# Reordered opening of the sandwich kernel: split row-line semaphore, narrower waits on the first scores, projections issued one at a time, half of the first layernorm on Pool

A Trainium2 kernel in raw Bass, reviewed for correctness before it was run.

## The reference

~~~python
import numpy as np
import jax
import jax.numpy as jnp
def _softmax(x, axis=-1):
    return jax.nn.softmax(x, axis=axis)
def _gelu(x):
    return jax.nn.gelu(x, approximate=True)
def _silu(x):
    return jax.nn.silu(x)
def _sigmoid(x):
    return jax.nn.sigmoid(x)
def _layernorm(x, axis=-1, eps=1e-05):
    m = jnp.mean(x, axis=axis, keepdims=True)
    v = jnp.var(x, axis=axis, keepdims=True)
    return (x - m) / jnp.sqrt(v + eps)
def _scatter_add(tgt, idx, src, axis=0):
    return tgt.at[idx].add(src)
def _segment_sum(src, seg, n):
    return jax.ops.segment_sum(src, seg, n)
kernel_name = 'mk_sandwich_d1_jaxref_r4_83e46d'
def setup_inputs(seed: int=0):
    np.random.seed(seed)
    _w = jnp.asarray
    def _L0_attn_setup():
        import jax, jax.numpy as jnp
        import numpy as np
        D_MODEL = 256
        NUM_HEADS = 16
        HEAD_DIM = D_MODEL // NUM_HEADS
        key = jax.random.key(seed)
        ks = jax.random.split(key, 5)
        B, S = (1, 1024)
        scale = 0.02
        return {'x': jax.random.normal(ks[0], (B, S, D_MODEL), dtype=jnp.float32), 'w_q': jax.random.normal(ks[1], (D_MODEL, D_MODEL), dtype=jnp.float32) * scale, 'w_k': jax.random.normal(ks[2], (D_MODEL, D_MODEL), dtype=jnp.float32) * scale, 'w_v': jax.random.normal(ks[3], (D_MODEL, D_MODEL), dtype=jnp.float32) * scale, 'w_o': jax.random.normal(ks[4], (D_MODEL, D_MODEL), dtype=jnp.float32) * scale}
    _L0_attn_in = _L0_attn_setup()
    def _L0_ffn_setup():
        import jax, jax.numpy as jnp
        import numpy as np
        DIM = 256
        def _reference_tuple_inner(x, W_r, W_k, W_v, mu_r, mu_k):
            B, T, C = x.shape
            x_prev = jnp.concatenate([jnp.zeros((B, 1, C), x.dtype), x[:, :-1, :]], axis=1)
            xr = mu_r * x + (1.0 - mu_r) * x_prev
            xk = mu_k * x + (1.0 - mu_k) * x_prev
            r = jax.nn.sigmoid(jnp.einsum('btc,dc->btd', xr, W_r))
            k = jnp.einsum('btc,dc->btd', xk, W_k)
            k_act = jnp.square(jax.nn.relu(k))
            out = r * jnp.einsum('btc,dc->btd', k_act, W_v)
            new_state = x[:, -1, :]
            return (out, new_state)
        key = jax.random.key(seed)
        ks = jax.random.split(key, 6)
        B, T, C = (8, 512, DIM)
        x = jax.random.normal(ks[0], (B, T, C), dtype=jnp.float32)
        s = 1.0 / np.sqrt(C)
        W_r = jax.random.uniform(ks[1], (C, C), jnp.float32, -s, s)
        W_k = jax.random.uniform(ks[2], (C, C), jnp.float32, -s, s)
        W_v = jax.random.uniform(ks[3], (C, C), jnp.float32, -s, s)
        mu_r = jax.random.uniform(ks[4], (C,), jnp.float32)
        mu_k = jax.random.uniform(ks[5], (C,), jnp.float32)
        return {'x': x, 'W_r': W_r, 'W_k': W_k, 'W_v': W_v, 'mu_r': mu_r, 'mu_k': mu_k}
    _L0_ffn_in = _L0_ffn_setup()
    _d = {'L0_attn_x': _L0_attn_in['x'], 'L0_attn_w_q': _L0_attn_in['w_q'], 'L0_attn_w_k': _L0_attn_in['w_k'], 'L0_attn_w_v': _L0_attn_in['w_v'], 'L0_attn_w_o': _L0_attn_in['w_o'], 'L0_ffn_W_r': _L0_ffn_in['W_r'], 'L0_ffn_W_k': _L0_ffn_in['W_k'], 'L0_ffn_W_v': _L0_ffn_in['W_v'], 'L0_ffn_mu_r': _L0_ffn_in['mu_r'], 'L0_ffn_mu_k': _L0_ffn_in['mu_k']}
    _x0 = _d['L0_attn_x']
    _d['L0_attn_x'] = jax.random.normal(jax.random.fold_in(jax.random.key(seed), 1), (8, 1024, 256), dtype=_x0.dtype)
    del _x0
    return _d
def reference(L0_attn_x, L0_attn_w_q, L0_attn_w_k, L0_attn_w_v, L0_attn_w_o, L0_ffn_W_r, L0_ffn_W_k, L0_ffn_W_v, L0_ffn_mu_r, L0_ffn_mu_k):
    def _L0_attn_ref(x, w_q, w_k, w_v, w_o):
        import jax, jax.numpy as jnp
        import numpy as np
        D_MODEL = 256
        NUM_HEADS = 16
        HEAD_DIM = D_MODEL // NUM_HEADS
        B, S, _ = x.shape
        q = x @ w_q.T
        k = x @ w_k.T
        v = x @ w_v.T
        q = q.reshape(B, S, NUM_HEADS, HEAD_DIM)
        k = k.reshape(B, S, NUM_HEADS, HEAD_DIM)
        v = v.reshape(B, S, NUM_HEADS, HEAD_DIM)
        scale = HEAD_DIM ** (-0.5)
        scores = jnp.einsum('bqhd,bkhd->bhqk', q, k) * scale
        weights = jax.nn.softmax(scores, axis=-1)
        out = jnp.einsum('bhqk,bkhd->bqhd', weights, v)
        concat = out.reshape(B, S, D_MODEL)
        return concat @ w_o.T
    def _L0_ffn_ref(x, W_r, W_k, W_v, mu_r, mu_k):
        import jax, jax.numpy as jnp
        import numpy as np
        DIM = 256
        def _reference_tuple_inner(x, W_r, W_k, W_v, mu_r, mu_k):
            B, T, C = x.shape
            x_prev = jnp.concatenate([jnp.zeros((B, 1, C), x.dtype), x[:, :-1, :]], axis=1)
            xr = mu_r * x + (1.0 - mu_r) * x_prev
            xk = mu_k * x + (1.0 - mu_k) * x_prev
            r = jax.nn.sigmoid(jnp.einsum('btc,dc->btd', xr, W_r))
            k = jnp.einsum('btc,dc->btd', xk, W_k)
            k_act = jnp.square(jax.nn.relu(k))
            out = r * jnp.einsum('btc,dc->btd', k_act, W_v)
            new_state = x[:, -1, :]
            return (out, new_state)
        return _reference_tuple_inner(x, W_r, W_k, W_v, mu_r, mu_k)[0]
    x = L0_attn_x
    x = x + _layernorm(_L0_attn_ref(_layernorm(x, axis=-1), L0_attn_w_q, L0_attn_w_k, L0_attn_w_v, L0_attn_w_o), axis=-1)
    x = x + _layernorm(_L0_ffn_ref(_layernorm(x, axis=-1), L0_ffn_W_r, L0_ffn_W_k, L0_ffn_W_v, L0_ffn_mu_r, L0_ffn_mu_k), axis=-1)
    return x
_drawn_inputs = setup_inputs
def setup_inputs(seed=0):
    import zlib
    import numpy as np
    out = dict(_drawn_inputs(seed))
    spreads = {}
    factors = {}
    for name, (base, spread) in spreads.items():
        noise = np.random.default_rng([zlib.crc32(name.encode()), seed]).standard_normal(out[name].shape)
        drawn = base * np.exp(spread * noise) if base else spread * noise
        out[name] = jnp.asarray(drawn.astype(out[name].dtype))
    for name, factor in factors.items():
        out[name] = (out[name] * factor).astype(out[name].dtype)
    return out
~~~

## The kernel before

This version passed the check below.

Parts that the change does not touch are left out, as marked.

~~~python
from contextlib import ExitStack
import collections
import itertools
import concourse.bass as bass
import numpy as np
from concourse import mybir
F32 = mybir.dt.float32
F32R = mybir.dt.float32r
BF16 = mybir.dt.bfloat16
I32 = mybir.dt.int32
ALU = mybir.AluOpType
ACT = mybir.ActivationFunctionType
AX = mybir.AxisListType
B, S, D, H = 8, 1024, 256, 16
EPS = 1e-5
SCALE = 0.25
RANGE = 40.0
TERMS = ((0, 0), (0, 1), (1, 0))
REST = "rest"
Q_RUNS = ((0, 0, 2), (2, 1, 1))
K_RUNS = ((0, 0, 1), (1, 0, 2))
ROWS, SHIFT = 50, 48
W_NAMES = ("wq", "wk", "wv", "wo", "wkf", "wvf", "wr")
class Engine:
    def __init__(self, sem):
        self.sem, self.n, self.queue = sem, 0, []
    def op(self, fn, *waits):
        self.n += 1
        self.queue.append((fn, waits, self.sem, 1))
        return (self.sem, self.n)
    def last(self):
        return (self.sem, self.n)
    def quiet(self, fn, *waits):
        self.queue.append((fn, waits, None, 0))
    def dma(self, fn, counter, *waits):
        counter[1] += 16
        self.queue.append((fn, waits, counter[0], 16))
        return (counter[0], counter[1])
def sandwich_kernel(nc, x, wpack, consts, out):
    with ExitStack() as ctx:
        def sb(name, shape, dt=F32):
            return ctx.enter_context(nc.sbuf_tensor(name, shape, dt))
        def sem(name):
            return ctx.enter_context(nc.semaphore(name))
        WH = sb("WH", [128, 7, 2, 256], F32R)
        WL = sb("WL", [128, 7, 2, 256], F32R)
# ... lines 47 to 54 left out
        A = sb("A", [128, 1024])
        Bf = [sb(f"B{i}", [128, 1024], F32R) for i in range(2)]
        C = [sb(f"C{i}", [128, 1024], F32R) for i in range(2)]
        Z = sb("Z", [128, 2, 516])
        CC = sb("CC", [128, 2, 16, 32])
        On = sb("On", [128, 512])
        T = [sb(f"T{i}", [128, 512]) for i in range(2)]
# ... lines 62 to 65 left out
        QS = [sb(f"QS{i}", [128, 2, 1024], F32R) for i in range(4)]
        KS = [sb(f"KS{i}", [128, 2, 1024], F32R) for i in range(4)]
        PT = [sb(f"PT{i}", [128, 4, 512]) for i in range(2)]
        V = [sb(f"V{i}", [128, 8, 16, 17]) for i in range(2)]
# ... lines 70 to 82 left out
        PS = [ctx.enter_context(nc.psum_tensor(f"S{i}", [128, 2, 512], F32)) for i in range(2)]
        PO = ctx.enter_context(nc.psum_tensor("O", [128, 512], F32))
        PM = [ctx.enter_context(nc.psum_tensor(f"M{i}", [128, 512], F32)) for i in range(3)]
        pe, act, dve, pool = (Engine(sem(f"s_{n}")) for n in ("pe", "act", "dve", "pool"))
        sp = Engine(None)
        s_const = [sem("s_const"), 0]
        s_w = [[sem(f"s_w{i}"), 0] for i in range(4)]
        s_xa = [[sem(f"s_xa{i}"), 0] for i in range(2)]
        s_xb = [[sem(f"s_xb{i}"), 0] for i in range(2)]
        s_out = [[sem(f"s_out{i}"), 0] for i in range(2)]
        s_qk = [[sem(f"s_qk{i}"), 0] for i in range(4)]
        s_first = [[sem(f"s_first{i}"), 0] for i in range(10)]
        s_rows, s_wide = [sem("s_rows"), 0], [sem("s_wide"), 0]
        s_scr = [[sem(f"s_scr{i}"), 0] for i in range(3)]
        scr = nc.dram_tensor("scr", [2, 16, 2, 16, 1024], F32, kind="Internal").ap()
        stored, scr_read = {}, {}
        g_pe, g_dve, g_sp = sem("g_pe"), sem("g_dve"), sem("g_sp")
        state = {"xA_read": None, "qk_read": None, "ln1": {}}
        x_here = {}
        def load_xa(b):
            for g in range(2):
                x_here[b, g] = sp.dma(lambda e, g=g: e.dma_start(
                    xA[:, 4 * g:4 * g + 4, :], x[b, g * 512:g * 512 + 512, :].rearrange("(t p) c -> p t c", p=128)),
                    s_xa[g], state["xA_read"])
        stage = {}
        xb_flat = [xB[i][:, :, :].rearrange("p t c -> p (t c)") for i in range(2)]
        def load_weights(eng, dst, *names):
            n, k = W_NAMES.index(names[0]), len(names)
            tok = eng.dma(lambda e: e.dma_start(dst[:, 0:512 * k], wpack[:, 512 * n:512 * (n + k)]), s_w[n // 2])
# ... lines 112 to 114 left out
        wide = CC[:, :, :, :].rearrange("p m y r -> p (m y r)")
        wide_here = act.dma(lambda e: e.dma_start(wide, wpack[:, 3588:4612]), s_wide)
        load_weights(act, A, "wq", "wk")
        sp.dma(lambda e: e.dma_start(ident[:, :], consts[:, 0:128]), s_const)
        sp.dma(lambda e: e.dma_start(mask[:, :], consts[:, 128:256]), s_const)
        c_here = sp.dma(lambda e: e.dma_start(mu[:, :], wpack[:, 3584:3588]), s_const)
        pool.op(lambda e: e.memset(ones[:, :], 1.0))
        half_set = pool.op(lambda e: e.memset(half[:, :], -0.5))
        lines = [pool.op(lambda e, i=i: e.memset(PT[i][0:2, :, :], 1.0 - i)) for i in range(2)]
        load_weights(sp, xb_flat[0], "wv", "wo")
        load_weights(sp, xb_flat[1], "wkf", "wvf")
        load_weights(sp, T[0], "wr")
        for qd, i, a in itertools.product(range(4), range(2), range(2)):
            rows_all = sp.dma(lambda e, a=a, i=i, dst=(KS, QS)[i][qd]: e.dma_start(
                dst[64 * a + SHIFT:64 * a + SHIFT + 2, :, :].bitcast(F32).rearrange("s p n -> s (p n)"),
                PT[i][0:2, :, :].rearrange("s j n -> s (j n)")), s_rows, *lines)
        on_set = dve.op(lambda e: e.memset(On[:, :], 1.0))
        def keep_warm(n):
            for i in range(n):
                tk["On_read"] = pe.op(lambda e: e.matmul(PS[1][:, 0, :], On[:, 0:128], On[:, :], start=True, stop=True),
                                      on_set)
        for i in range(2):
            v_ones = dve.op(lambda e, i=i: e.memset(V[i][:, :, :, 16:17], 1.0))
        tk = {"acc_free": dve.op(lambda e: e.memset(PO[:, :], 1.0))}
        bank_free, freed_at = [[], [], []], [-9, -9, -9]
        waiting = []
        tile, took, now = [[], []], [0.0, 0.0], [None, None]
        step_now = [-9]
        resting = []
        class Block:
            cost, banks = 2, 1
            def __init__(self, chain, half, ready, done, queued=(), tokens=None):
                self.chain, self.half, self.ready, self.done = chain, half, ready, done
                self.seen, self.queued, self.tokens = None, queued, tokens
        class Turn:
            cost, banks = 1, 1
            def __init__(self, chain, src, ready, done, tokens=None):
                self.chain, self.src, self.ready, self.done = chain, src, ready, done
                self.seen, self.queued, self.tokens = None, (), tokens
        def until_rest(work):
            for said in work or ():
                if said == REST:
# ... lines 157 to 160 left out
        def free_bank(k, d):
            bank_free[k] = [d]
            freed_at[k], freed_as[k] = step_now[0], next(freed)
        def choose(age):
            behind = set()
            banks = [k for k in range(3) if bank_free[k] is not None and step_now[0] >= freed_at[k] + age]
            banks.sort(key=lambda k: freed_as[k])
            for block in waiting:
                if block.chain not in behind and block.seen is not None and step_now[0] >= block.seen + age \
                        and len(banks) >= block.banks and all(key in tk for key in block.queued):
                    if isinstance(block, Turn) and now[0] is not None and now[0].tokens == block.tokens is not None:
                        return None
                    waiting.remove(block)
                    block.bank = banks[:block.banks]
                    block.waits = [(*block.ready(), *bank_free[k]) for k in block.bank]
                    for k in block.bank:
                        bank_free[k] = None
                    return block
                behind.add(block.chain)
            return None
        def queue(ops, *waits):
            return [(cost, fn, waits if k == 0 else ()) for k, (cost, fn) in enumerate(ops)]
        def turn(block):
            k, = block.bank
            for t in range(4):
                fn = lambda e, t=t: e.transpose(PM[k][:, t * 128:t * 128 + 128], block.src(t), ident[:, :])
                if t < 3:
                    pe.quiet(fn, *(block.waits[0] if t == 0 else ()))
                else:
                    p = pe.op(fn)
            until_rest(block.done(k, PM[k], p))
        def begin(age, turns):
# ... lines 193 to 198 left out
            if now[0] is not None:
                tile[0] = queue(now[0].half(PM[now[0].bank[0]], 0), *now[0].waits[0])
            if now[1] is not None:
                tile[1] = queue(now[1].half(PM[now[1].bank[0]], 1), now[1].token)
            return bool(tile[0] or tile[1])
        def emit(limit0, limit1, ends):
            while True:
# ... lines 206 to 208 left out
                a = min(able, key=lambda a: took[a])
                cost, fn, waits = tile[a].pop(0)
                took[a] += cost
                if tile[a]:
                    pe.quiet(fn, *waits)
                else:
                    ends[a] = pe.op(fn, *waits)
        def step_part(age, turns):
            fresh = not (tile[0] or tile[1])
# ... lines 218 to 229 left out
        def pump(left, age=1, between=None):
            for block in waiting:
                if block.seen is None and block.ready() is not None:
                    block.seen = step_now[0]
            need = sum(block.cost for block in waiting) + bool(tile[0] or tile[1])
            doubled[0] = not doubled[0] and need > left and step_now[0] % 32 > 9
            turns = []
# ... lines 237 to 240 left out
            for block in turns:
                turn(block)
        def run_all():
            while waiting or tile[0] or tile[1] or now[0] or resting:
                pump(0, 0)
                again, resting[:] = resting[:], []
# ... lines 247 to 250 left out
        def feature_half(name, mt, moving):
            n = W_NAMES.index(name)
            def half(m, a):
                rows, out = rows_of(a), []
                for k, (c, (i, j)) in enumerate(itertools.product(range(2), TERMS)):
# ... lines 256 to 260 left out
        def token_half(name, still):
            n = W_NAMES.index(name)
            def half(m, a):
                rows, out = rows_of(a), []
                for k, (t, c, (i, j)) in enumerate(itertools.product(range(2), range(2), TERMS)):
# ... lines 266 to 279 left out
        def side():
            return dve if copier[0] == "act" else pool
        def copy(dst, src, *waits):
            if copier[0] == "act":
                return act.op(lambda e: e.activation(dst, src, ACT.Copy), *waits)
            return dve.op(lambda e: e.tensor_copy(dst, src), *waits)
        v_ready = {}
        v_read = {}
# ... lines 288 to 292 left out
        ln1_r = {}
        def ln1_stats(b, g):
            ts = range(4 * g, 4 * g + 4)
            toks = [dve.op(lambda e, t=t: e.bn_stats(st[:, t, :], xA[:, t, :]), x_here[b, g]) for t in ts]
            for t, k in zip(ts, toks):
                d = dve.op(lambda e, t=t: e.bn_aggr(mv[:, t, :], st[:, t, :]), k)
            cols = slice(4 * g, 4 * g + 4)
            p = pool.op(lambda e, cols=cols: e.tensor_scalar(ve[:, cols], mv[:, cols, 1], EPS, None, ALU.add),
                        d)
            ln1_r[g] = pool.op(lambda e, cols=cols: e.tensor_tensor(rs1[:, cols], ve[:, cols], half[:, cols],
                                                                    ALU.pow), p, half_set)
        def ln1_norm(b, g):
            for t in range(4 * g, 4 * g + 4):
                d = dve.op(lambda e, t=t: e.tensor_scalar(xA[:, t, :], xA[:, t, :], mv[:, t, 0:1],
                                                          rs1[:, t:t + 1], ALU.subtract, ALU.mult), ln1_r[g])
            state["ln1"][b, g] = d
        def p_turn(b, g, c):
            def ready():
                return (state["ln1"][b, g], c_here) if (b, g) in state["ln1"] else None
            def done(k, m, p):
                cols = slice(g * 512, g * 512 + 512)
                state["xA_read"] = p
                d = copy(xnT[0][:, c, cols], m[:, :], p, state["qk_read"])
# ... lines 316 to 325 left out
        def p_qk(b, i, mt, n):
            cols = slice(n * 512, n * 512 + 512)
            def done(k, m, p):
                state["qk_read"] = p
                u = i if b else next(sent) % 3
# ... lines 331 to 338 left out
                part_read[u] = [tok]
                stored[b, mt, i, n] = tok
            return Block("ahead", feature_half(("wq", "wk")[i], mt, lambda j, c, rows: xnT[j][rows, c, cols]),
                         xnt_of(b, n, "wk"), done, tokens=n)
        def p_v(b, g):
            def still(i, c, t, rows):
                return xnT[i][rows, c, (2 * g + t) * 128:(2 * g + t) * 128 + 128]
            def done(k, m, p):
                d = copy(
                    V[b % 2][:, 2 * g:2 * g + 2, :, 0:16],
                    m[:, :].rearrange("p (t h r) -> p t h r", t=2, h=16), p, v_read.get(b - 2), v_ones)
                free_bank(k, d)
                v_ready[b, g] = d
                if meanwhile:
                    meanwhile.pop(0)()
                state["qk_read"] = p
            return Block("ahead", token_half("wv", still), xnt_of(b, g // 2, "wv"), done, tokens=g // 2)
        def p_direct(i, p, n):
            cols, dst = slice(n * 512, n * 512 + 512), (QS, KS)[i][0]
            def done(k, m, tok):
                state["qk_read"] = tk["B_read"] = tok
                for a in range(2):
                    rows = slice(64 * a, 64 * a + SHIFT)
                    if n:
                        h = dve.op(lambda e, rows=rows: e.tensor_copy(dst[rows, p, cols], m[rows, :]), tok)
                    else:
                        h = act.op(lambda e, rows=rows: e.activation(dst[rows, p, cols], m[rows, :], ACT.Copy), tok)
                for a in range(2):
                    rows = slice(64 * a + 32 * i, 64 * a + 32 * i + 16)
                    d = dve.op(lambda e, rows=rows: e.tensor_tensor(dst[rows, p, cols], m[rows, :],
                                                                    dst[rows, p, cols].bitcast(F32), ALU.subtract), h)
                free_bank(k, d)
                here.setdefault((0, 0, i, n), []).append(d)
                if meanwhile:
                    meanwhile.pop(0)()
            def half(m, a):
                rows, out = rows_of(a), []
                for k, (c, (j, l)) in enumerate(itertools.product(range(2), TERMS)):
                    still = Bf[j][rows, 512 * i + 256 * c + 128 * p:512 * i + 256 * c + 128 * p + 128]
                    out.append((.216, lambda e, k=k, still=still, v=xnT[l][rows, c, cols]: e.matmul(
                        m[:, :], still, v, start=(a != 1 and k == 0), stop=(a != 0 and k == 5))))
                return out
            return Block("ahead", half, xnt_of(0, n, "wide"), done, tokens=n)
        meanwhile = []
        def spread(b, qd, tensors=(0, 1), halves=(0, 1), counter=None):
            counter = counter or s_qk[qd]
            cols = slice(512 * halves[0], 512 * halves[-1] + 512)
            for i in tensors:
                dst, runs = ((QS, Q_RUNS), (KS, K_RUNS))[i]
                waits = [stored[b, qd // 2, i, n] for n in halves] + [quad_done.get((b - 1, qd)), rows_all]
                for a, (slot, j, n) in itertools.product(range(2), runs):
                    tok = sp.dma(lambda e, i=i, dst=dst, a=a, slot=slot, j=j, n=n: e.dma_start(
                        dst[qd][64 * a + 16 * slot:64 * a + 16 * (slot + n), :, cols].bitcast(F32),
                        scr[i, 4 * qd + a:4 * qd + 4:2, j:j + n, :, cols].rearrange("h j r n -> (j r) h n")),
                        counter, *waits)
            for i, n in itertools.product(tensors, halves):
                here[b, qd, i, n] = [tok]
            scr_read[qd // 2] = (scr_read.get(qd // 2, []) + [tok])[-2:]
        C16 = sb("C16", [16, 2, 128])
        R16 = sb("R16", [16, 2, 128])
        gen = [0]
        last_exp = {}
        def maxima(b, qd, hf):
            n = gen[0]
            gen[0] += 1
            exps = list(last_exp.values())
            all_here = here[b, qd, 0, hf] + here[b, qd, 1, 0] + here[b, qd, 1, 1]
            def on_pe(e):
                for w_ in exps + all_here + [rows_all]:
                    e.wait_ge(w_[0], w_[1])
                for u in range(16):
                    a, p, qt = u // 8, u // 4 % 2, 4 * hf + u % 4
                    rows = slice(64 * a, 64 * a + SHIFT)
                    if u >= 2:
                        e.wait_ge(g_dve, 19 * n + u - 1)
                    for kh in range(2):
                        ins = e.matmul(PS[u % 2][:, kh, :], QS[qd][rows, p, qt * 128:qt * 128 + 128],
                                       KS[qd][rows, p, kh * 512:kh * 512 + 512], start=True, stop=True)
                    ins.then_inc(g_pe, 1)
                e.wait_ge(g_dve, 19 * n + 16)
# ... lines 419 to 431 left out
                    e.wait_ge(g_sp, 128 * n)
                e.tensor_scalar(tmp[:, 0, :], PS[0][0:16, 0, 0:128], -1.0, None, ALU.mult).then_inc(g_dve, 1)
                e.wait_ge(g_dve, 19 * n + 17)
                e.tensor_copy(rows[:, 0, :].bitcast(F32R), tmp[:, 0, :]).then_inc(g_dve, 1)
                e.wait_ge(g_dve, 19 * n + 18)
                e.tensor_tensor(rows[:, 1, :].bitcast(F32R), tmp[:, 0, :], rows[:, 0, :], ALU.subtract)\
                    .then_inc(g_dve, 1)
            def on_sp(e):
                e.wait_ge(g_dve, 19 * n + 19)
                e.wait_ge(rows_all[0], rows_all[1])
                for a, p, t in itertools.product(range(2), range(2), range(2)):
                    at, row = 64 * a + SHIFT + t, 8 * a + 4 * p
                    e.dma_start(QS[qd][at:at + 1, p, 512 * hf:512 * hf + 512].bitcast(F32)
                                .rearrange("a (q n) -> a q n", n=128), rows[row:row + 4, t, :]).then_inc(g_sp, 16)
            pe.queue.append((on_pe, "if", None, 0))
            dve.queue.append((on_dve, "if", None, 0))
            sp.queue.append((on_sp, "if", None, 0))
        exp_of, pv_of, s_of = {}, {}, {}
        steps = [(b, qd, hf, kt) for b in range(B) for hf in range(2) for qd in range(4) for kt in range(8)]
        def scores(i, *pairs):
            b, qd, hf, kt = steps[i]
            if kt == 0 and 0 in pairs:
                maxima(b, qd, hf)
            for p in pairs:
                waits = [rows_all, *here[b, qd, 0, hf], *here[b, qd, 1, kt // 4]]
                if (i - 1, p) in exp_of:
                    waits.append(exp_of[i - 1, p])
                for a in range(2):
                    rows = slice(64 * a, 64 * a + ROWS)
                    fn = lambda e, p=p, a=a, rows=rows: e.matmul(
                        PS[p][:, a, :], KS[qd][rows, p, kt * 128:kt * 128 + 128],
                        QS[qd][rows, p, hf * 512:hf * 512 + 512], start=True, stop=True)
                    if a == 0:
                        pe.quiet(fn, *waits)
                    else:
                        s_of[i, p] = pe.op(fn)
                e_fn = lambda e, p=p: e.activation(PT[i % 2][:, 2 * p:2 * p + 2, :], PS[p][:, :, :], ACT.Exp,
                                                   scale=SCALE)
                exp_of[i, p] = act.op(e_fn, s_of[i, p], pv_of.get(i - 2))
                last_exp[p] = exp_of[i, p]
        def values(i):
            b, qd, hf, kt = steps[i]
            g = i // 8
            waits = [exp_of[i, 0], exp_of[i, 1], v_ready[b, kt // 2]]
            if kt == 0:
                waits.append(tk["acc_free"])
            for j in range(4):
                fn = lambda e, j=j: e.matmul(PO[32 * j:32 * j + 17, :], V[b % 2][:, kt, 4 * qd + j, :],
                                             PT[i % 2][:, j, :], start=(kt == 0), stop=(kt == 7))
                if j < 3:
                    pe.quiet(fn, *waits)
                    waits = []
                else:
# ... lines 485 to 562 left out
        def norm_stats(g, src, *ready):
# ... lines 564 to 569 left out
            return r, d
        def normed(n, dst, src, *waits):
            return dve.op(lambda e: e.tensor_scalar(dst, src, mvh[:, n, 0:1], rsh[:, n:n + 1],
                                                    ALU.subtract, ALU.mult), *waits)
        def o_y(u, g):
            hf = u % 2
            def done(k, m, p):
                tk["cT_read"] = p
                r, d0 = norm_stats(g, lambda t: m[:, t * 256:t * 256 + 256], p)
# ... lines 579 to 605 left out
        def o_z(u, c):
            def done(k, m, p):
                d = copy(Z[:, c, 1:513], m[:, :], p, tk.get("Z_read"), *(part_read[2] if u == 0 else ()))
                free_bank(k, d)
# ... lines 610 to 656 left out
        def last_mix(u, c):
            def mixed(c, out, col, *waits):
                diff = lent_last[c][1]
                return dve.op(lambda e: e.scalar_tensor_tensor(
                    out=out, in0=diff[:, :], scalar=mu[:, col + c:col + c + 1], in1=Z[:, c, 0:512],
                    op0=ALU.mult, op1=ALU.add), *waits)
            def lower(dst, src, cols, hi):
                return dve.op(lambda e: e.tensor_tensor(dst[1][:, cols], src, dst[0][:, cols].bitcast(F32),
                                                        ALU.subtract), hi)
# ... lines 666 to 682 left out
        def o_k(u, mt):
            def done(k, m, p):
                k1, r, f1 = borrow()
                if u == 2 * B - 1:
# ... lines 687 to 723 left out
        def o_r(u, g):
            def done(k, m, p):
                tk["B_read"] = p
                sg = sig_of(u, g)
# ... lines 728 to 741 left out
        def o_v(u, g):
            b, hf = u // 2, u % 2
            def done(k, m, p):
                tk["C_read"] = p
                cols = slice(g * 512, g * 512 + 512)
# ... lines 747 to 760 left out
                if u == 2 * B - 1:
                    out_done[hf] = sp.dma(lambda e: e.dma_start(
                        out[b, hf * 512 + g * 256:hf * 512 + g * 256 + 256, :].rearrange("(t p) c -> p t c", p=128),
                        xB[hf][:, ts, :]), s_out[hf], q)
                elif g == 1:
                    out_done[hf] = sp.dma(lambda e: e.dma_start(
                        out[b, hf * 512:hf * 512 + 512, :].rearrange("(t p) c -> p t c", p=128),
                        xB[hf][:, :, :]), s_out[hf], tk["added", hf], q)
                tk["added", hf] = q
            def still(i, c, t, rows):
                return C[i][rows, c * 512 + (2 * g + t) * 128:c * 512 + (2 * g + t) * 128 + 128]
            return Block("behind", token_half("wvf", still), have(("kact", u, 0), ("kact", u, 1), more=("wvf",)), done,
                         (("sig", u, g),))
        FIRST = "Q00 K00 V2 K01 V3 Q10 K10 K11 Q01 Q11"
        EVEN = "W3 T00 T01 y0 y1 Q00 K00 T10 T11 z0 z1 k0 k1 r0 r1 v0 v1 Q01 K01"
        ODD = "y0 y1 z0 z1 k0 k1 r0 r1 v0 v1 Q10 K10 Q11 K11 V0 V1 V2"
        LN1_AT = (2, 6, 13, 16)
        SPREAD_AT = (12, 18, 26)
        FIRST_SPREADS = {3: [(1, (0, 1), (0,))], 6: [(1, (1,), (1,))], 7: [(2, (0, 1), (0,))], 8: [(2, (1,), (1,))],
                         10: [(3, (0, 1), (0,)), (3, (1,), (1,))], 16: [(qd, (0,), (1,)) for qd in range(4)]}
        def block(b, u, word):
            at = [int(d) for d in word[1:]]
            if word[0] == "W":
                if b == 1:
                    return
                b, word = b - 1, "V"
            if word[0] in "TQKVDE":
                if b == B:
                    return
                waiting.append(p_turn(b, *at) if word[0] == "T" else p_v(b, *at) if word[0] == "V" else
                               p_direct("DE".index(word[0]), *at) if word[0] in "DE" else
                               p_qk(b, "QK".index(word[0]), *at))
                if waiting[-1].ready() is not None:
                    waiting[-1].seen = step_now[0] - 1
            elif u >= 0:
                waiting.append({"y": o_y, "z": o_z, "k": o_k, "r": o_r, "v": o_v}[word[0]](u, *at))
        def split_weights(names):
            for name in names:
                n = W_NAMES.index(name)
                src, here = stage[name]
                hi = WH[:, n, :, :].rearrange("p a b -> p (a b)")
                lo = WL[:, n, :, :].rearrange("p a b -> p (a b)")
                if name == "wvf":
                    d = dve.op(lambda e, src=src: e.tensor_scalar(src, src, 0.5, None, ALU.mult), here)
                    d = copy(hi, src, d)
                else:
                    d = copy(hi, src, here)
                split_of[name] = dve.op(lambda e, lo=lo, src=src, hi=hi: e.tensor_tensor(lo, src, hi.bitcast(F32),
                                                                                      ALU.subtract), d)
        def run(words):
            for word in words.split():
                block(0, 0, word)
            run_all()
        split_of = {}
        m0, m1 = PS[0][:, 0, 0:256], PS[0][:, 1, 0:256]
        keep_warm(3)
        for n, m in ((0, m0), (1, m1)):
            for t in range(2):
                for k in range(2):
                    wt = stage[("wq", "wk")[n]][0][:, k * 256 + t * 128:k * 256 + t * 128 + 128]
                    fn = lambda e, m=m, t=t, k=k, wt=wt: e.matmul(m[:, t * 128:t * 128 + 128], wt, wt,
                                                                  start=(k == 0), stop=(k == 1))
                    grams = pe.op(fn, stage["wq"][1])
        keep_warm(2)
        ln1_stats(0, 0)
        ln1_norm(0, 0)
        for i in range(2):
            cols = slice(512 * i, 512 * i + 512)
            d = copy(Bf[0][:, cols], wide[:, cols], wide_here)
            split_of["wide"] = tk["CC_read"] = dve.op(lambda e, cols=cols: e.tensor_tensor(
                Bf[1][:, cols], wide[:, cols], Bf[0][:, cols].bitcast(F32), ALU.subtract), d)
        run("T00 T01")
        keep_warm(2)
        ln1_stats(0, 1)
        ks, temp, fs = borrow()
        gram = temp[:, 0:256]
        for t in range(2):
            d = dve.op(lambda e, t=t: e.tensor_tensor(gram[:, t * 128:t * 128 + 128],
                                                      m0[:, t * 128:t * 128 + 128], mask[:, :], ALU.mult),
                       grams, c_here, *fs)
        d = dve.op(lambda e: e.tensor_tensor(temp[:, 256:512], m1, gram, ALU.mult), d)
        gram_set = dve.op(lambda e: e.tensor_reduce(gsm[:, 0:2], temp[:, 256:512].rearrange("p (t n) -> p t n", t=2),
                                                    AX.X, ALU.add), d)
        scratch_free[ks] = [gram_set]
        flagging = [gram_set]
        def sum_heads():
            p = pe.op(lambda e: e.matmul(m0[:, 0:2], mask[:, :], gsm[:, 0:2], start=True, stop=True), *flagging)
            lim = (RANGE / (SCALE * D)) ** 2
            flagging[:] = [dve.op(lambda e: e.tensor_scalar(gsm[:, 2:4], m0[:, 0:2], lim, None, ALU.is_lt), p)]
        def sum_all():
            p = pe.op(lambda e: e.matmul(m1[0:1, 0:2], ones[:, :], gsm[:, 2:4], start=True, stop=True),
                      *flagging, half_set)
            d = dve.op(lambda e: e.tensor_reduce(gsm[0:1, 4:5], m1[0:1, 0:2], AX.X, ALU.add), p)
            flagging[:] = [dve.op(lambda e: e.tensor_scalar(flag[0:1, 0:1], gsm[0:1, 4:5], 255.5, None, ALU.is_lt),
                                  d)]
        meanwhile[:] = [lambda: ln1_norm(0, 1), lambda: (split_weights(["wv"]), sum_heads(), keep_warm(1)),
                       lambda: (keep_warm(2), sum_all()), lambda: None, lambda: split_weights(["wq", "wk"])]
        run("D00 E00 D10 E10 T10 T11 V0 V1 E01 E11")
        flagged, = flagging
        load_xa(1)
        scores(0, 0, 1)
        copier[0] = "dve"
        for u in range(2 * B):
            b, hf = u // 2, u % 2
            if u == 0:
                for word in FIRST.split():
                    block(0, -1, word)
            for word in (EVEN, ODD)[hf].split():
                block(b + 1, u - 1, word)
            for s in range(32):
                i = step_now[0] = 32 * u + s
                nxt = i + 1 < len(steps)
                if nxt:
                    scores(i + 1, 0)
                if s == 12:
                    load_xb(u)
                rested, resting[:] = resting[:], []
                age = 2 if b + 1 == B and s < (5 if hf else 20) else 1
                pump(0 if u == 0 and s < 9 else 32 - s, age, (lambda: scores(i + 1, 1)) if nxt else None)
                values(i)
                go = 2
                for work in rested[:go]:
                    until_rest(work)
                resting[:0] = rested[go:]
                if u == 0 and 7 <= s < 11:
                    split_weights([("wr", "wo", "wkf", "wvf")[s - 7]])
                if u == 0:
                    for work in FIRST_SPREADS.get(s, ()):
                        spread(0, *work, s_first.pop())
                if u == 0 and s in (2, 3, 4, 5):
                    (ln1_stats, ln1_norm)[s % 2](1, s // 2 - 1)
                if b + 2 < B and (hf, s) == (0, 20):
                    load_xa(b + 2)
                if hf == 1 and s in LN1_AT and b + 2 < B:
                    k = LN1_AT.index(s)
                    (ln1_stats, ln1_norm)[k % 2](b + 2, k // 2)
                if b + 1 < B and hf == 1 and s in SPREAD_AT:
                    spread(b + 1, SPREAD_AT.index(s))
            if b + 1 < B and hf == 1:
                spread(b + 1, 3)
        copier[0] = "act"
        run_all()
        def rest_no_more():
            while resting:
                again, resting[:] = resting[:], []
                for work in again:
                    until_rest(work)
        idle = xA[:, 0:2, :].rearrange("p t c -> p (t c)")
        for word in "3 y0 y1 8 z0 z1 5 k0 k1 r0 r1 v0 v1".split():
            if word.isdigit():
                for k in range(int(word)):
                    pe.quiet(lambda e: e.matmul(PS[1][:, 0, :], ident[:, :], idle, start=True, stop=True),
                             *exp_of.values(), state["ln1"][B - 1, 0])
                continue
            if word not in ("y1", "v1"):
                rest_no_more()
            block(B, 2 * B - 1, word)
            waiting[-1].seen = step_now[0]
            piece = choose(0)
            if isinstance(piece, Turn):
                turn(piece)
                continue
            m = PM[piece.bank[0]]
            ops = piece.half(m, 2)
            for k, (_, fn) in enumerate(ops):
                if k + 1 < len(ops):
                    pe.quiet(fn, *(piece.waits[0] if k == 0 else ()))
                else:
                    p = pe.op(fn)
            until_rest(piece.done(piece.bank[0], m, p))
        rest_no_more()
        program = ctx.enter_context(nc.Block())
        def play(e, eng):
            reg = None
            waited = {}
            for fn, waits, sm, by in eng.queue:
                if isinstance(waits, str):
                    if reg is None:
                        e.wait_ge(flagged[0], flagged[1])
# ... lines 940 to 975 left out
def kernel(**inputs):
# ... lines 977 to 995 left out
    args = [nc.dram_tensor(n, a.shape, _mybir.dt.from_np(a.dtype), kind="ExternalInput").ap()
            for n, a in arrays.items()]
    args.append(nc.dram_tensor("out_dram", (B, S, D), _mybir.dt.float32, kind="ExternalOutput").ap())
# ... lines 999 to 1002 left out
~~~

## The change

The change shortens the time before the first attention scores. The constant rows of quad 0 get their own semaphore, so the first scores need not wait for the row DMAs of quads 1 to 3, and each head pair waits only for its own projections. The opening blocks are issued in an explicit order by `alone`, with the range check slotted between them. The second half of the first layernorm moves to Pool, and V0 and V1 are pushed behind the first scores.

~~~diff
--- before.py
+++ after.py
@@ -91,9 +91,9 @@
         s_xb = [[sem(f"s_xb{i}"), 0] for i in range(2)]
         s_out = [[sem(f"s_out{i}"), 0] for i in range(2)]
         s_qk = [[sem(f"s_qk{i}"), 0] for i in range(4)]
         s_first = [[sem(f"s_first{i}"), 0] for i in range(10)]
-        s_rows, s_wide = [sem("s_rows"), 0], [sem("s_wide"), 0]
+        s_rows, s_rows0, s_wide = [sem("s_rows"), 0], [sem("s_rows0"), 0], [sem("s_wide"), 0]
         s_scr = [[sem(f"s_scr{i}"), 0] for i in range(3)]
         scr = nc.dram_tensor("scr", [2, 16, 2, 16, 1024], F32, kind="Internal").ap()
         stored, scr_read = {}, {}
         g_pe, g_dve, g_sp = sem("g_pe"), sem("g_dve"), sem("g_sp")
@@ -123,12 +123,15 @@
         lines = [pool.op(lambda e, i=i: e.memset(PT[i][0:2, :, :], 1.0 - i)) for i in range(2)]
         load_weights(sp, xb_flat[0], "wv", "wo")
         load_weights(sp, xb_flat[1], "wkf", "wvf")
         load_weights(sp, T[0], "wr")
+        rows_of_quad = [None, None]
         for qd, i, a in itertools.product(range(4), range(2), range(2)):
-            rows_all = sp.dma(lambda e, a=a, i=i, dst=(KS, QS)[i][qd]: e.dma_start(
+            tok = sp.dma(lambda e, a=a, i=i, dst=(KS, QS)[i][qd]: e.dma_start(
                 dst[64 * a + SHIFT:64 * a + SHIFT + 2, :, :].bitcast(F32).rearrange("s p n -> s (p n)"),
-                PT[i][0:2, :, :].rearrange("s j n -> s (j n)")), s_rows, *lines)
+                PT[i][0:2, :, :].rearrange("s j n -> s (j n)")), s_rows if qd else s_rows0, *lines)
+            rows_of_quad[min(qd, 1)] = tok
+        rows_all = rows_of_quad[1]
         on_set = dve.op(lambda e: e.memset(On[:, :], 1.0))
         def keep_warm(n):
             for i in range(n):
                 tk["On_read"] = pe.op(lambda e: e.matmul(PS[1][:, 0, :], On[:, 0:128], On[:, :], start=True, stop=True),
@@ -300,11 +303,11 @@
             p = pool.op(lambda e, cols=cols: e.tensor_scalar(ve[:, cols], mv[:, cols, 1], EPS, None, ALU.add),
                         d)
             ln1_r[g] = pool.op(lambda e, cols=cols: e.tensor_tensor(rs1[:, cols], ve[:, cols], half[:, cols],
                                                                     ALU.pow), p, half_set)
-        def ln1_norm(b, g):
+        def ln1_norm(b, g, eng=dve):
             for t in range(4 * g, 4 * g + 4):
-                d = dve.op(lambda e, t=t: e.tensor_scalar(xA[:, t, :], xA[:, t, :], mv[:, t, 0:1],
+                d = eng.op(lambda e, t=t: e.tensor_scalar(xA[:, t, :], xA[:, t, :], mv[:, t, 0:1],
                                                           rs1[:, t:t + 1], ALU.subtract, ALU.mult), ln1_r[g])
             state["ln1"][b, g] = d
         def p_turn(b, g, c):
             def ready():
@@ -348,39 +351,31 @@
                     V[b % 2][:, 2 * g:2 * g + 2, :, 0:16],
                     m[:, :].rearrange("p (t h r) -> p t h r", t=2, h=16), p, v_read.get(b - 2), v_ones)
                 free_bank(k, d)
                 v_ready[b, g] = d
-                if meanwhile:
-                    meanwhile.pop(0)()
                 state["qk_read"] = p
             return Block("ahead", token_half("wv", still), xnt_of(b, g // 2, "wv"), done, tokens=g // 2)
         def p_direct(i, p, n):
             cols, dst = slice(n * 512, n * 512 + 512), (QS, KS)[i][0]
             def done(k, m, tok):
                 state["qk_read"] = tk["B_read"] = tok
                 for a in range(2):
                     rows = slice(64 * a, 64 * a + SHIFT)
-                    if n:
-                        h = dve.op(lambda e, rows=rows: e.tensor_copy(dst[rows, p, cols], m[rows, :]), tok)
-                    else:
-                        h = act.op(lambda e, rows=rows: e.activation(dst[rows, p, cols], m[rows, :], ACT.Copy), tok)
+                    h = act.op(lambda e, rows=rows: e.activation(dst[rows, p, cols], m[rows, :], ACT.Copy), tok)
                 for a in range(2):
                     rows = slice(64 * a + 32 * i, 64 * a + 32 * i + 16)
                     d = dve.op(lambda e, rows=rows: e.tensor_tensor(dst[rows, p, cols], m[rows, :],
                                                                     dst[rows, p, cols].bitcast(F32), ALU.subtract), h)
                 free_bank(k, d)
                 here.setdefault((0, 0, i, n), []).append(d)
-                if meanwhile:
-                    meanwhile.pop(0)()
             def half(m, a):
                 rows, out = rows_of(a), []
                 for k, (c, (j, l)) in enumerate(itertools.product(range(2), TERMS)):
                     still = Bf[j][rows, 512 * i + 256 * c + 128 * p:512 * i + 256 * c + 128 * p + 128]
                     out.append((.216, lambda e, k=k, still=still, v=xnT[l][rows, c, cols]: e.matmul(
                         m[:, :], still, v, start=(a != 1 and k == 0), stop=(a != 0 and k == 5))))
                 return out
             return Block("ahead", half, xnt_of(0, n, "wide"), done, tokens=n)
-        meanwhile = []
         def spread(b, qd, tensors=(0, 1), halves=(0, 1), counter=None):
             counter = counter or s_qk[qd]
             cols = slice(512 * halves[0], 512 * halves[-1] + 512)
             for i in tensors:
@@ -403,9 +398,9 @@
             gen[0] += 1
             exps = list(last_exp.values())
             all_here = here[b, qd, 0, hf] + here[b, qd, 1, 0] + here[b, qd, 1, 1]
             def on_pe(e):
-                for w_ in exps + all_here + [rows_all]:
+                for w_ in exps + all_here + rows_of_quad:
                     e.wait_ge(w_[0], w_[1])
                 for u in range(16):
                     a, p, qt = u // 8, u // 4 % 2, 4 * hf + u % 4
                     rows = slice(64 * a, 64 * a + SHIFT)
@@ -437,9 +432,10 @@
                 e.tensor_tensor(rows[:, 1, :].bitcast(F32R), tmp[:, 0, :], rows[:, 0, :], ALU.subtract)\
                     .then_inc(g_dve, 1)
             def on_sp(e):
                 e.wait_ge(g_dve, 19 * n + 19)
-                e.wait_ge(rows_all[0], rows_all[1])
+                for w_ in rows_of_quad:
+                    e.wait_ge(w_[0], w_[1])
                 for a, p, t in itertools.product(range(2), range(2), range(2)):
                     at, row = 64 * a + SHIFT + t, 8 * a + 4 * p
                     e.dma_start(QS[qd][at:at + 1, p, 512 * hf:512 * hf + 512].bitcast(F32)
                                 .rearrange("a (q n) -> a q n", n=128), rows[row:row + 4, t, :]).then_inc(g_sp, 16)
@@ -452,9 +448,15 @@
             b, qd, hf, kt = steps[i]
             if kt == 0 and 0 in pairs:
                 maxima(b, qd, hf)
             for p in pairs:
-                waits = [rows_all, *here[b, qd, 0, hf], *here[b, qd, 1, kt // 4]]
+                if b == qd == 0:
+                    waits = [rows_of_quad[0], flagging[0], *here[0, 0, 0, hf][2 * p:], *here[0, 0, 1, kt // 4][2 * p:]]
+                    if not p:
+                        waits = [w for w in waits if w not in (here[0, 0, 0, hf] + here[0, 0, 1, kt // 4])]
+                        waits += here[0, 0, 0, hf][:1] + here[0, 0, 1, kt // 4][:1]
+                else:
+                    waits = [*rows_of_quad, *here[b, qd, 0, hf], *here[b, qd, 1, kt // 4]]
                 if (i - 1, p) in exp_of:
                     waits.append(exp_of[i - 1, p])
                 for a in range(2):
                     rows = slice(64 * a, 64 * a + ROWS)
@@ -770,14 +772,15 @@
             def still(i, c, t, rows):
                 return C[i][rows, c * 512 + (2 * g + t) * 128:c * 512 + (2 * g + t) * 128 + 128]
             return Block("behind", token_half("wvf", still), have(("kact", u, 0), ("kact", u, 1), more=("wvf",)), done,
                          (("sig", u, g),))
-        FIRST = "Q00 K00 V2 K01 V3 Q10 K10 K11 Q01 Q11"
+        ALONE = ("V1 Q00", "K00")
+        FIRST = "V2 K01 V3 Q10 K10 K11 Q01 Q11"
         EVEN = "W3 T00 T01 y0 y1 Q00 K00 T10 T11 z0 z1 k0 k1 r0 r1 v0 v1 Q01 K01"
         ODD = "y0 y1 z0 z1 k0 k1 r0 r1 v0 v1 Q10 K10 Q11 K11 V0 V1 V2"
         LN1_AT = (2, 6, 13, 16)
         SPREAD_AT = (12, 18, 26)
-        FIRST_SPREADS = {3: [(1, (0, 1), (0,))], 6: [(1, (1,), (1,))], 7: [(2, (0, 1), (0,))], 8: [(2, (1,), (1,))],
+        FIRST_SPREADS = {2: [(1, (0, 1), (0,))], 6: [(1, (1,), (1,))], 7: [(2, (0, 1), (0,))], 8: [(2, (1,), (1,))],
                          10: [(3, (0, 1), (0,)), (3, (1,), (1,))], 16: [(qd, (0,), (1,)) for qd in range(4)]}
         def block(b, u, word):
             at = [int(d) for d in word[1:]]
             if word[0] == "W":
@@ -806,12 +809,25 @@
                 else:
                     d = copy(hi, src, here)
                 split_of[name] = dve.op(lambda e, lo=lo, src=src, hi=hi: e.tensor_tensor(lo, src, hi.bitcast(F32),
                                                                                       ALU.subtract), d)
-        def run(words):
-            for word in words.split():
-                block(0, 0, word)
-            run_all()
+        def alone(b, u, word, then=None):
+            block(b, u, word)
+            waiting[-1].seen = step_now[0]
+            piece = choose(0)
+            if isinstance(piece, Turn):
+                turn(piece)
+                return
+            m = PM[piece.bank[0]]
+            ops = piece.half(m, 2)
+            for k, (_, fn) in enumerate(ops):
+                if k + 1 < len(ops):
+                    pe.quiet(fn, *(piece.waits[0] if k == 0 else ()))
+                else:
+                    p = pe.op(fn)
+            if then:
+                then()
+            until_rest(piece.done(piece.bank[0], m, p))
         split_of = {}
         m0, m1 = PS[0][:, 0, 0:256], PS[0][:, 1, 0:256]
         keep_warm(3)
         for n, m in ((0, m0), (1, m1)):
@@ -822,17 +838,19 @@
                                                                   start=(k == 0), stop=(k == 1))
                     grams = pe.op(fn, stage["wq"][1])
         keep_warm(2)
         ln1_stats(0, 0)
+        ln1_stats(0, 1)
         ln1_norm(0, 0)
+        ln1_norm(0, 1, pool)
         for i in range(2):
             cols = slice(512 * i, 512 * i + 512)
             d = copy(Bf[0][:, cols], wide[:, cols], wide_here)
             split_of["wide"] = tk["CC_read"] = dve.op(lambda e, cols=cols: e.tensor_tensor(
                 Bf[1][:, cols], wide[:, cols], Bf[0][:, cols].bitcast(F32), ALU.subtract), d)
-        run("T00 T01")
-        keep_warm(2)
-        ln1_stats(0, 1)
+        for word in ("T00", "T01"):
+            alone(0, 0, word)
+        keep_warm(1)
         ks, temp, fs = borrow()
         gram = temp[:, 0:256]
         for t in range(2):
             d = dve.op(lambda e, t=t: e.tensor_tensor(gram[:, t * 128:t * 128 + 128],
@@ -852,30 +870,42 @@
                       *flagging, half_set)
             d = dve.op(lambda e: e.tensor_reduce(gsm[0:1, 4:5], m1[0:1, 0:2], AX.X, ALU.add), p)
             flagging[:] = [dve.op(lambda e: e.tensor_scalar(flag[0:1, 0:1], gsm[0:1, 4:5], 255.5, None, ALU.is_lt),
                                   d)]
-        meanwhile[:] = [lambda: ln1_norm(0, 1), lambda: (split_weights(["wv"]), sum_heads(), keep_warm(1)),
-                       lambda: (keep_warm(2), sum_all()), lambda: None, lambda: split_weights(["wq", "wk"])]
-        run("D00 E00 D10 E10 T10 T11 V0 V1 E01 E11")
+        alone(0, 0, "D00")
+        alone(0, 0, "E00", sum_heads)
+        alone(0, 0, "T10")
+        alone(0, 0, "D10", sum_all)
+        alone(0, 0, "T11")
+        split_weights(["wv"])
+        alone(0, 0, "E10")
         flagged, = flagging
+        alone(0, 0, "E01")
+        alone(0, 0, "E11")
         load_xa(1)
         scores(0, 0, 1)
-        copier[0] = "dve"
+        alone(0, 0, "V0")
+        split_weights(["wq", "wk"])
         for u in range(2 * B):
             b, hf = u // 2, u % 2
-            if u == 0:
-                for word in FIRST.split():
-                    block(0, -1, word)
-            for word in (EVEN, ODD)[hf].split():
-                block(b + 1, u - 1, word)
             for s in range(32):
                 i = step_now[0] = 32 * u + s
+                if (u, s) == (0, len(ALONE)):
+                    copier[0] = "dve"
+                    for word in FIRST.split():
+                        block(0, -1, word)
+                if s == (0 if u else len(ALONE)):
+                    for word in (EVEN, ODD)[hf].split():
+                        block(b + 1, u - 1, word)
                 nxt = i + 1 < len(steps)
                 if nxt:
                     scores(i + 1, 0)
                 if s == 12:
                     load_xb(u)
                 rested, resting[:] = resting[:], []
+                if u == 0 and s < len(ALONE):
+                    for word in ALONE[s].split():
+                        alone(0, -1, word)
                 age = 2 if b + 1 == B and s < (5 if hf else 20) else 1
                 pump(0 if u == 0 and s < 9 else 32 - s, age, (lambda: scores(i + 1, 1)) if nxt else None)
                 values(i)
                 go = 2
@@ -886,10 +916,10 @@
                     split_weights([("wr", "wo", "wkf", "wvf")[s - 7]])
                 if u == 0:
                     for work in FIRST_SPREADS.get(s, ()):
                         spread(0, *work, s_first.pop())
-                if u == 0 and s in (2, 3, 4, 5):
-                    (ln1_stats, ln1_norm)[s % 2](1, s // 2 - 1)
+                if u == 0 and s in (4, 5, 6, 7):
+                    (ln1_stats, ln1_norm)[s % 2](1, s // 2 - 2)
                 if b + 2 < B and (hf, s) == (0, 20):
                     load_xa(b + 2)
                 if hf == 1 and s in LN1_AT and b + 2 < B:
                     k = LN1_AT.index(s)
@@ -913,22 +943,9 @@
                              *exp_of.values(), state["ln1"][B - 1, 0])
                 continue
             if word not in ("y1", "v1"):
                 rest_no_more()
-            block(B, 2 * B - 1, word)
-            waiting[-1].seen = step_now[0]
-            piece = choose(0)
-            if isinstance(piece, Turn):
-                turn(piece)
-                continue
-            m = PM[piece.bank[0]]
-            ops = piece.half(m, 2)
-            for k, (_, fn) in enumerate(ops):
-                if k + 1 < len(ops):
-                    pe.quiet(fn, *(piece.waits[0] if k == 0 else ()))
-                else:
-                    p = pe.op(fn)
-            until_rest(piece.done(piece.bank[0], m, p))
+            alone(B, 2 * B - 1, word)
         rest_no_more()
         program = ctx.enter_context(nc.Block())
         def play(e, eng):
             reg = None
~~~

## The check

The check is the build for the chip, then a run in the instruction-level simulator with its race detector on. The run must end, and the outputs must be finite and agree with the reference within bounds. The ways it can end:

A. it passes
B. a data race: two accesses to the same memory (SBUF, PSUM or DRAM) that nothing orders, a PSUM bank conflict among them
C. a semaphore race: a wait that different increments can meet, or an increment or clear that is not ordered with a wait and can change what the wait sees
D. deadlock or hang: instructions wait on each other for ever, whether the build finds the cycle, the simulator stops, or the run times out
E. NaN or inf turns up in an output or on the way
F. wrong values: finite, but they differ from the reference by more than the check allows
G. a read of memory that was never written or still holds another tile's data, or an access out of bounds
H. the build refuses the kernel: no space, an operand or instruction that the hardware rules do not allow, or a check of the builder such as low-precision accumulation
I. the chip stops the program with an error

## The review, before the run

**1. Waits of the first scores (highest risk).** For `b == qd == 0`, `scores` now waits on `rows_of_quad[0], flagging[0]` plus slices of `here`. `p_direct.done` appends one token per block, so `here[0,0,0,0]` is [D00, D10] and `here[0,0,1,0]` is [E00, E10]. The slice is `[2 * p:]`. For p=1 that is `[2:]` of a two-element list, which is empty. For p=0 the filter leaves only `[:1]`, meaning D00 and E00. The p=1 matmuls therefore carry no wait on D10 or E10.

Another PE wait might cover them. `alone` frees each bank before the next block, so the three PM banks rotate:
- bank 0: T00, E00, T11, E11
- bank 1: T01, T10, E10, V0
- bank 2: D00, D10, E01

E01 takes D10's bank and so waits for D10's last DVE op. E10's bank is next taken by V0, which is queued after `scores(0, 0, 1)`. E01 and E11 otherwise need T10, T11 and the wide split, all earlier on DVE than E10. `flagging[0]` comes from `sum_all`, queued before D10's `done`.

So at step 0 the p=1 matmul reads `KS[0][rows, 1, 0:128]`. Nothing orders it after E10's ACT copies and DVE subtracts into `KS[0][..., 1, 0:512]`. The times are close too: about 2.6 us of E01 and E11 on PE against two ACT copies and two DVE subtracts. From i=1 on, the bank waits of V0, V1 and Q00 close this hole.

**2. PT as source of the row DMAs.** The 16 row DMAs read `PT[i][0:2, :, :]`, and exp later overwrites all of PT. The old wait on `rows_all` in `scores` ordered those reads before exp, through `s_of`. Now steps 0 to 7 wait only for `s_rows0` = 64.

The twelve DMAs on `s_rows` (192) for quads 1 to 3 still read PT[0] and PT[1]. Exp at i=0 writes PT[0], and at i=1 it writes PT[1]. Its waits are `s_of[i, p]` and `pv_of.get(i - 2)`, the latter None for both. The waits in `maxima` sit inside the `"if"` branch, which bounded data does not take. The first spread that waits on `rows_all` is on SP at s=2 and does not gate ACT. The twelve are issued after the four on `s_rows0`, so `s_rows0` reaching 64 says nothing about the other twelve. This is a second unordered pair, a write after a read.

**3. Semaphore counts.** `s_rows0` gets 4×16 = 64 and `s_rows` 12×16 = 192. Each wait is for the full total, so no partial count can satisfy it. Safe.

**4. Layernorm on Pool.** `ln1_norm(0, 1, pool)` waits `ln1_r[1]`, which follows the DVE aggregate and x. T10 and T11 wait its Pool token. `load_xa(1)` follows T11 through `xA_read`, so mv and rs1 are not rewritten early. All operands are in SBUF. Safe.

**5. PS[0] after the gram check.** DVE reads m0 and m1, and `flagging[0]` follows the last read. Both pairs wait for it. `keep_warm` into PS[1] is PE only. Safe.

**6. Order and deadlock.** The wv split precedes V0, and wq and wk are split before Q00. Q00 and K00 have been issued by the spread at s=2. V1 precedes the values of step 2, and V2 heads FIRST. FIRST enters `waiting` only after the opening's last `alone`, so `choose(0)` picks the intended block there. No cycle seen.

**7. Spreads.** They write rows 0 to 47 of each half, disjoint from rows 48 and 49. Safe.

**8. Numerics.** The formulas are unchanged. If E10's residual were read early the values would be wrong, but the missing order should be reported first.

Least trust: the wait list in `scores` for `b == qd == 0`. It lost both E10 and the PT readers.

Chances: A 0.09, B 0.80, C 0.02, D 0.02, E 0.01, F 0.02, G 0.02, H 0.02, I 0.00.

Forecast: B.

## The result

The version failed with a data race.

~~~text
RaceCondition: Single-core race (core 0)
READ(KS0) without proper synchronization with prior op WRITE(KS0) which is Activation instruction #16, but this READ is only synchronized with Activation instructions through #14.
Prior Instruction I-2494 : ACT Activation wait:S[s_pe]>=24 out=[dt.float32r@KS0_set+1024:[[2048, 48], [1, 512]]] in=[dt.float32@M1_set:[[512, 48], [1, 512]], 0, 1, 0] func=ActivationFunctionType.Copy  update:S[s_act]++1
Current Instruction I-11018 :  PE Matmult out=[dt.float32@S1_set:[[1024, 128], [1, 512]]] in=[dt.float32r@QS0_set+1024:[[2048, 50], [1, 512]], dt.float32r@KS0_set+1024:[[2048, 50], [1, 128]]] start_tensor_calc=True stop_tensor_calc=True tile_size=(64, 128) tile_position=(0, 0) 
~~~

## The repair

A later version passed the same check. Against the failing version:

~~~diff
--- before.py
+++ after.py
@@ -443,23 +443,20 @@
             dve.queue.append((on_dve, "if", None, 0))
             sp.queue.append((on_sp, "if", None, 0))
         exp_of, pv_of, s_of = {}, {}, {}
         steps = [(b, qd, hf, kt) for b in range(B) for hf in range(2) for qd in range(4) for kt in range(8)]
         def scores(i, *pairs):
             b, qd, hf, kt = steps[i]
             if kt == 0 and 0 in pairs:
                 maxima(b, qd, hf)
             for p in pairs:
-                if b == qd == 0:
-                    waits = [rows_of_quad[0], flagging[0], *here[0, 0, 0, hf][2 * p:], *here[0, 0, 1, kt // 4][2 * p:]]
-                    if not p:
-                        waits = [w for w in waits if w not in (here[0, 0, 0, hf] + here[0, 0, 1, kt // 4])]
-                        waits += here[0, 0, 0, hf][:1] + here[0, 0, 1, kt // 4][:1]
+                if b == qd == hf == 0:
+                    waits = [*rows_of_quad, flagged, here[0, 0, 0, hf][p], here[0, 0, 1, kt // 4][p]]
                 else:
                     waits = [*rows_of_quad, *here[b, qd, 0, hf], *here[b, qd, 1, kt // 4]]
                 if (i - 1, p) in exp_of:
                     waits.append(exp_of[i - 1, p])
                 for a in range(2):
                     rows = slice(64 * a, 64 * a + ROWS)
                     fn = lambda e, p=p, a=a, rows=rows: e.matmul(
                         PS[p][:, a, :], KS[qd][rows, p, kt * 128:kt * 128 + 128],
                         QS[qd][rows, p, hf * 512:hf * 512 + 512], start=True, stop=True)
~~~

## Why

**The lines.** `p_direct.done` appends one token per block, after both loops: `here.setdefault((0, 0, i, n), []).append(d)`. Hence `here[0, 0, 1, 0]` holds two tokens, from E00 and E10, and `here[0, 0, 0, 0]` those of D00 and D10. The new wait list slices them with `[2 * p:]`. For p=1 this is `[2:]` of a two-element list, which is empty. The slice would fit a list with two tokens per block. Pair 1 is left with `rows_of_quad[0]` and `flagging[0]`, and `sum_all`, which makes the flag, is queued before E10.

**The message.** The current instruction writes S1 and reads `KS0_set+1024` over 128 columns and `QS0_set+1024`. Offset 1024 is p=1. K columns from 0 give kt=0, Q columns from 0 give hf=0, and tile position (0, 0) gives a=0. With E10 as the prior write, this is `scores(0, 0, 1)`, pair 1.

The prior instruction writes 48 partitions by 512 columns at the same offset and waits `S[s_pe]>=24`. Counting `pe.op` in the printed lines:
- warm-up 3, grams 11, warm-up 13
- T00 14, T01 15, warm-up 16
- D00 17, E00 18, `sum_heads` 19
- T10 20, D10 21, `sum_all` 22
- T11 23, E10 24

So it is E10's first ACT copy. Its source M1 agrees with E10 holding bank 1.

What PE had waited for earlier stops short of that copy. E01 reuses D10's bank, and E01 and E11 need T10 and T11, all issued before E10. The next user of E10's bank is V0, queued after `scores(0, 0, 1)`. PE is therefore ordered only up to an earlier ACT instruction. The visible ACT operations put T11's copy two before E10's first copy, which fits "#14" against "#16"; parts that could add ACT operations are left out. E10's DVE subtracts into part of the same bytes lie in the same hole, though the message names only the ACT write.

**The repair.** `here[0, 0, 1, kt // 4][p]` and `here[0, 0, 0, hf][p]` name the block of the pair. For p=1 at kt=0 the K token is E10's last DVE subtract. That subtract waits for `h`, the second ACT copy, so both copies and both subtracts precede the matmul. This is a real semaphore wait and cures the fault.

The added `hf == 0` belongs to the new index. At hf=1, `spread` sets `here[b, qd, i, n] = [tok]`, one token, and `[1]` would fail. In the failing version pair 1 at hf=1 also had an empty Q slice, but pair 0 waits for that token earlier in PE's queue.

`flagged` in place of `flagging[0]` is the same token and has nothing to do with the fault.

`*rows_of_quad` does not touch the reported race. It restores the wait for the twelve row DMAs of quads 1 to 3, which read PT, before the exps that overwrite PT. By the printed code that order was missing at i=0 and i=1 as well.

**Not settled.** The run stopped at the first race, so it does not show whether the checker would also have reported the PT pair. No run shown here has the index corrected with `rows_of_quad[0]` kept.

## On a chip

It can do harm: the skill's architecture page says engines run in parallel and synchronise only through semaphores, so pair 1's first matmul could read K rows that E10 has not yet written and give wrong scores. E01 and E11 stand between E10 and that read on PE, so the copies may usually win; no chip run is shown, and the odds are not known.

## The review in hindsight

The review was right on letter, buffer and instruction. The deciding step was to count how many tokens `done` appends ("one token per block") and evaluate `[2 * p:]` on a list of that length. It then followed the bank rotation to see whether another PE wait covered the gap. That second step separated D10, which E01's bank wait covers, from E10, which nothing covers until V0. The message agrees on each point: bank M1, S1 as output, `KS0_set+1024`, E10's copy.

Its second pair, the row DMAs reading PT against the first exps, was neither confirmed nor refuted by this run; the repair does restore the wait that closes it. One small omission: it treated the slice only for two-element lists. At hf=1 the Q list has one token, so pair 1 is empty there too, and is ordered only because pair 0 waits first on the same queue.

## What to carry to other kernels

When a wait list is narrowed by a slice, count what the producer appends and evaluate the slice for every index, since an empty slice drops the wait without an error. Then follow the queue to see which other waits still stand before the access: here a bank reused in time covered D10, and one reused just after the scores did not cover E10. When one semaphore is split in two, list everything the old wait ordered, including reads by DMAs that later writes depend on.
